# A change to a kernel

A Trainium2 kernel in raw Bass. Each change is traced through the code before it is run; then its result is given, and at the end why.

## The inputs

The reference program's inputs, by name, type and shape:

~~~text
L0_attn_x: float32 [8, 512, 128]
L0_attn_Wq: float32 [128, 128]
L0_attn_bq: float32 [128]
L0_attn_Wk: float32 [128, 128]
L0_attn_bk: float32 [128]
L0_attn_Wv: float32 [128, 128]
L0_attn_bv: float32 [128]
L0_attn_Wo: float32 [128, 128]
L0_attn_bo: float32 [128]
L0_ffn_W1: float32 [8, 128, 512]
L0_ffn_b1: float32 [8, 512]
L0_ffn_W2: float32 [8, 512, 128]
L0_ffn_b2: float32 [8, 128]
L0_ffn_Wr: float32 [128, 8]
L0_ffn_br: float32 [8]
L1_attn_Wq: float32 [128, 128]
L1_attn_Wk: float32 [128, 128]
L1_attn_Wv: float32 [128, 128]
L1_attn_Wo: float32 [128, 128]
L1_ffn_router_w: float32 [16, 128]
L1_ffn_router_b: float32 [16]
L1_ffn_w1: float32 [16, 128, 512]
L1_ffn_b1: float32 [16, 512]
L1_ffn_w2: float32 [16, 512, 128]
L1_ffn_b2: float32 [16, 128]
~~~

## The kernel

This version passes the check below. Parts that the changes do not touch are left out, as marked.

~~~python
from contextlib import ExitStack
import concourse.bass as bass
import numpy as np
from concourse import mybir
ALU = mybir.AluOpType
ACT = mybir.ActivationFunctionType
F32 = mybir.dt.float32
BF16 = mybir.dt.bfloat16
I32 = mybir.dt.int32
U32 = mybir.dt.uint32
AX_X = mybir.AxisListType.X
P = 128
D = 128
BATCHES, SEQ = 8, 512
TOKENS = BATCHES * SEQ
NT = TOKENS // P
GT = SEQ // P
NG = NT // GT
HEADS = 16
HD = D // HEADS
# ... lines 21 to 23 left out
CAPACITY = -(-5 * TOKENS * 2 // (4 * 16))
E0, S0 = 8, 2
E1, S1 = 16, CAPACITY // P
MOE = [dict(E=E0, S=S0, tiles=TOKENS * 2 // (S0 * P) + E0 - 1), dict(E=E1, S=S1, tiles=E1)]
assert CAPACITY == S1 * P
SLOTS = max(m["tiles"] * m["S"] * P for m in MOE)
PAIRS = 2 * TOKENS
REGION = TOKENS + S0 * P
SPARE = MOE[0]["tiles"] * S0 * P - PAIRS
ROW = D + 1
TAG = 65536.0
NEG = -3.0e38
WROW = FC * P + FC * D + FC + D
# ... lines 37 to 45 stand in the diff
def constant_layout():
    at, out = 0, {}
    for name, n in [("ident", P), ("before", P), ("ones", P), ("tokid", NT), ("eoff", E1),
                    ("region", E1), ("jtab", 16), ("tile", MOE[0]["tiles"]),
                    ("tilerow", MOE[0]["tiles"]),
                    ("trash", SLOTS // P), ("blockmask", D), ("headmask", HEADS),
                    ("rope_c", SEQ), ("rope_s", SEQ)]:
# ... lines 53 to 91 left out
def build(nc, x_in, cst_in, w_in, ex0_in, ex1_in, out):
# ... lines 93 to 96 left out
    with ctx:
        def sb(name, shape, dt=F32):
            return ctx.enter_context(nc.sbuf_tensor(name, shape, dt))
        def sem(name):
            return ctx.enter_context(nc.semaphore(name))
        X = sb("X", [P, NT, D])
# ... lines 103 to 109 left out
        XS = sb("XS", [P, 2, GT, D])
        XT = sb("XT", [P, 2, SEQ])
        PS = ctx.enter_context(nc.psum_tensor("PS", [P, 8 * 512], F32))
        def bank(n, a=0, b=512):
            return PS[:, 512 * n + a:512 * n + b]
# ... lines 115 to 117 left out
        def wt(name):
            a, n = WL[name]
            return WT[:, a:a + n]
        ident = cst("ident")
# ... lines 122 to 140 left out
        cv = Carver()
# ... lines 142 to 161 left out
        XP = cv([RING, S1, ROW])
        XPT = cv([PAIR, S1 * P])
        HT = cv([PAIR, FC, S1 * P])
        YS = cv([RING, S1, D])
# ... lines 166 to 179 stand in the diff
        OT = cv([SEQ])
        RD = cv([GT, 4])
        AO = cv([GT, D])
        AT = cv([SEQ])
        cv.at = at_weights
        QF = cv([2, 2, SEQ])
        QT = cv([2, SEQ])
        QR = cv([2, 2, SEQ])
        QP = cv([2, PARTS, 2, SEQ], BF16)
        assert cv.at <= at_main
        cv = Carver()
# ... lines 191 to 195 left out
        LKF = cv([2, GT, D])
        LV = cv([2, GT, D + 1])
        BD = cv([2, D + HEADS])
        LRD = cv([2, GT, HEADS])
        LDN = cv([2, GT, HEADS])
        LAO = cv([2, GT, D])
        LAT = cv([2, SEQ])
        ZERO = sb("ZERO", [P, S0, ROW])
        ones_bf = sb("ones_bf", [P, P], BF16)
        before_bf = sb("before_bf", [P, P], BF16)
# ... lines 206 to 213 stand in the diff
        s_dve, s_pool_chain = sem("dve_step"), sem("pool_step")
        s_var, s_sd = sem("variance_ready"), sem("deviation_ready")
        s_xs, s_tr, s_xt = sem("xs_ready"), sem("xs_transposed"), sem("xt_ready")
# ... lines 217 to 230 left out
        s_comb = sem("group_combined")
        s_out = sem("out_stored")
        s_proj, s_rope, s_rot = sem("projected"), sem("rope_read"), sem("qk_roped")
# ... lines 234 to 242 stand in the diff
        s_av, s_ot = sem("av_done"), sem("av_copied")
        s_tp, s_td = sem("av_transposed"), sem("av_normalised")
        s_ap, s_at, s_op, s_od = sem("ao_transposed"), sem("at_copied"), sem("wo_done"), sem("residual_done")
# ... lines 246 to 288 left out
        def _(sp):
            xs, n = x_in.rearrange("(t p) d -> p t d", p=P), NT // XCHUNKS
            for c in range(XCHUNKS):
                if c == 1:
                    sp.dma_start(CST[:, :], cst_in).then_inc(s_cst, 16)
                    sp.dma_start(WT[:, :], w_in).then_inc(s_wt, 16)
                sp.dma_start(X[:, n * c:n * c + n, :], xs[:, n * c:n * c + n, :]).then_inc(s_x[c], 16)
            sp.wait_ge(s_zero, 1)
            for e in range(E1):
                sp.dma_start(BUFS[1][e * REGION:e * REGION + CAPACITY, :].rearrange("(p r) c -> p r c", p=P),
                             ZERO[:, 0:1, :].to_broadcast((P, S1, ROW))).then_inc(s_cleared, 16)
# ... lines 300 to 307 stand in the diff
                if not (isinstance(i, int) and i == 0):
                    sp.wait_ge(s_comb, i * 2 + (f * NG + u - 1))
                for k in range(2):
                    sp.dma_start(YC[:, u, k], src[:, k, bass.ds(i * (2 * GT) + u * GT, GT), :])\
# ... lines 312 to 316 left out
            def moe(L):
# ... lines 318 to 321 left out
                S, tiles, ex = m["S"], m["tiles"], ex_in[SUBLAYERS[L] == FFN1]
# ... lines 323 to 333 left out
                def load(i, c):
                    tau, r = i * RING + c, c % RING
                    if S == S0:
                        row = sp.value_load(TS[0:1, bass.ds(tau, 1)], min_val=0, max_val=E0 * REGION + SPARE - S0 * P)
                        e = sp.value_load(ET[0:1, bass.ds(tau, 1)], min_val=0, max_val=E0 - 1)
                    else:
                        row, e = tau * REGION, tau
                    if not (isinstance(i, int) and i == 0 and c < RING):
                        sp.wait_ge(s_yc, T0 + tau - (RING - 1))
                    sp.dma_start(XP[:, r, 0:S, :], buf[bass.ds(row, S * P), :]
                                 .rearrange("(j p) c -> p j c", p=P)).then_inc(s_xp[r], 16)
                    sp.dma_start(WE[:, r, :], ex[bass.ds(e, 1)].rearrange("o p n -> p (o n)"))\
                      .then_inc(s_we[r], 16)
# ... lines 347 to 349 left out
                for i in range(0, whole):
                    for c in range(RING):
                        load(i, RING + c)
                for c in range(RING * (whole + 1), tiles):
                    load(0, c)
                for r in range(RING):
                    sp.wait_ge(s_yo[r], scattered0(f + 1, r))
                fetch(L, 0, 0)
                fetch(L, 0, 1)
# ... lines 359 to 417 stand in the diff
                elif kind == ATTN:
                    attention(L)
            L = len(SUBLAYERS) - 1
            res = out.rearrange("(t p) d -> p t d", p=P)
            def deliver(i, u):
                t0 = i * (2 * GT) + u * GT
                sp.wait_ge(s_comb, i * 2 + (NG * ffn_of(L) + u + 1))
                sp.dma_start(res[:, bass.ds(t0, GT), :], X[:, bass.ds(t0, GT), :]).then_inc(s_out, 16)
# ... lines 426 to 431 left out
            sp.wait_ge(s_out, 16 * NG)
        @block.gpsimd
        def _(pool):
# ... lines 435 to 438 left out
                S, tiles = m["S"], m["tiles"]
# ... lines 440 to 462 left out
            def attention(L):
                pool.wait_ge(s_comb, NG * (ffn_of(L) - 1) + 1)
                pool.memset(QS[64:STACK], 0.0).then_inc(s_fill, 1)
                pool.memset(KS[64:STACK], 1.0).then_inc(s_fill, 1)
                pool.wait_ge(s_fill, 2)
                for i in range(0, NG // 2):
                    for u in range(2):
                        pool.wait_ge(s_rope, i * 8 + (4 * u + 4))
                        pool.tensor_tensor(QF[:, u], QF[:, u], QT[:, :, :], ALU.add).then_inc(s_rot, 1)
                        pool.wait_ge(s_hi, i * 2 + u + 1)
# ... lines 473 to 488 stand in the diff
                elif kind == ATTN:
                    attention(L)
        @block.scalar
        def _(act):
            def deviation(L, i=None, u=0):
                if i is None and not fused(L):
# ... lines 495 to 500 left out
            def transposed_group(L, i, u):
                act.wait_ge(s_tr, i * 2 + (NG * L + u + 1))
                act.activation(XT[:, u, :], bank(u), ACT.Copy).then_inc(s_xt, 1)
            def moe(L):
                f = ffn_of(L)
                m, T0 = moe_of(f), TILES0[ffn_of(L)]
                S, tiles = m["S"], m["tiles"]
# ... lines 508 to 511 left out
                def rows(i, u, more=True):
# ... lines 513 to 541 left out
            def attention(L):
                deviation(L)
                def ahead(i, u):
                    deviation(L, i, u)
                    transposed_group(L, i, u)
                def split(i, u):
                    act.wait_ge(s_rot, i * 2 + (u + 1))
                    if not (isinstance(i, int) and i == 0):
                        act.wait_ge(s_qd[u], i * STORES)
                    act.activation(QP[:, u, 0], QF[:, u], ACT.Copy).then_inc(s_hi, 1)
                    act.wait_ge(s_r1, i * 2 + (u + 1))
                    act.activation(QP[:, u, 1], QR[:, u], ACT.Copy).then_inc(s_mid, 1)
                def step(i):
                    ahead(i, 1)
                    split(i, 0)
                    ahead(i + 1, 0)
                    split(i, 1)
                ahead(0, 0)
                step(0)
                for i in range(1, NG // 2 - 1):
                    step(i)
# ... lines 563 to 610 stand in the diff
                    n = i * 2 + (u + 1)
                    act.wait_ge(s_lq, n)
                    act.activation(LQE[:, u], bank(4), ACT.Exp).then_inc(s_lqe, 1)
                    act.wait_ge(s_lk, n)
                    if not (isinstance(i, int) and i == 0):
                        act.wait_ge(s_kv, n - 2)
                    act.activation(LV[:, u, :, 0:D],
                                   PS[:, 1024:2048].rearrange("p (a b) -> p a b", a=GT)[:, :, D:2 * D],
                                   ACT.Copy).then_inc(s_lv, 1)
# ... lines 620 to 622 left out
                def back(i, u):
                    n = i * 2 + (u + 1)
                    act.wait_ge(s_la, n)
                    act.activation(LAT[:, u], bank(7), ACT.Copy).then_inc(s_lat, 1)
# ... lines 627 to 650 left out
        def _(pe):
            pe.wait_ge(s_cst, 16)
            pe.wait_ge(s_wt, 16)
            def transpose_group(L, i, u):
                pe.wait_ge(s_xs, i * 2 + (NG * L + u + 1))
                for j in range(GT):
                    mm = pe.transpose(bank(u, P * j, P * j + P), XS[:, u, j, :], ident)
                mm.then_inc(s_tr, 1)
            def moe(L):
# ... lines 660 to 664 left out
                def logits(i, u):
# ... lines 666 to 668 left out
                    for j in range(GT):
                        mm = pe.matmul(bank(2 + u, E * j, E * j + E), XT[:, u, P * j:P * j + P], wr,
# ... lines 671 to 683 left out
                def step(i, u):
                    ranks(i, u)
                    if not (isinstance(i, int) and i == NG // 2 - 1 and u == 1):
                        logits(i + u, 1 - u)
                    if not (isinstance(i, int) and i == NG // 2 - 1):
                        transpose_group(L, i + 1, u)
# ... lines 690 to 704 left out
                def turn(i, c):
# ... lines 706 to 709 left out
                    for s in range(S):
                        mm = pe.transpose(bank(4, P * s, P * s + P), XP[:, r, s, 0:D], ident)
                    mm.then_inc(s_xpt, 1)
                def hidden(i, c):
# ... lines 714 to 716 left out
                    for q in range(FC):
                        if not (isinstance(i, int) and i == 0 and c == 0 and q < chunks_held(S)):
                            pe.wait_ge(s_g, tau * FC + (T0 * FC + q + 1 - chunks_held(S)))
                        for a in range(0, N, 512):
                            b = min(N, a + 512)
                            mm = pe.matmul(hidden_chunk(S, q)[:, a:b],
                                           WE[:, r, q * P:q * P + P], XPT[:, c % PAIR, a:b], start=True, stop=True)
                        mm.then_inc(s_h, 1)
                def outputs(i, c):
# ... lines 726 to 729 left out
                    for s in range(S):
                        for q in range(FC):
                            mm = pe.matmul(PS[:, 3072 + P * s:3072 + P * s + P], HT[:, c % PAIR, q, P * s:P * s + P],
# ... lines 733 to 738 left out
                def steps(i):
                    for c in range(1, RING + 1):
                        turn(i, c + 1)
                        hidden(i, c)
                        outputs(i, c - 1)
# ... lines 744 to 752 left out
            def attention(L):
                def front(i, u):
                    pe.wait_ge(s_xt, i * 2 + (NG * L + u + 1))
                    first = isinstance(i, int) and i == 0 and u == 0
                    for n, w in enumerate(("wq", "wqr", "wk", "wkr")):
                        if not first:
                            pe.wait_ge(s_rope, i * 8 + (4 * u + n - 3))
                        pe.matmul(bank(2 + n), wt(w), XT[:, u, :], start=True, stop=True).then_inc(s_proj, 1)
                    if not first:
                        pe.wait_ge(s_va, i * 2 + u)
                    for j in range(GT):
                        mm = pe.matmul(bank(6, P * j, P * j + P), XT[:, u, P * j:P * j + P], wt("wv"),
                                       start=True, stop=True)
                    mm.then_inc(s_proj, 1)
                def step(i):
                    front(i, 0)
                    transpose_group(L, i, 1)
                    front(i, 1)
                    transpose_group(L, i + 1, 0)
                transpose_group(L, 0, 0)
                step(0)
                for i in range(1, NG // 2 - 1):
                    step(i)
                front(NG // 2 - 1, 0)
# ... lines 777 to 890 stand in the diff
                    transpose_group(L, i, u)
                def f2(i, u):
                    n = i * 2 + (u + 1)
                    pe.wait_ge(s_xt, n + NG * L)
                    pe.matmul(bank(4), wt("lq"), XT[:, u, :], start=True, stop=True).then_inc(s_lq, 1)
                def f3(i, u):
# ... lines 897 to 900 left out
                    for j in range(GT):
                        mm = pe.matmul(KVb[:, j, :], XT[:, u, P * j:P * j + P], wt("lkv"), start=True, stop=True)
                    mm.then_inc(s_lk, 1)
                def b1(i, u):
# ... lines 905 to 908 left out
                    for j in range(GT):
                        mm = pe.matmul(bank(4, 0, D + 1), LKF[:, u, j, :], LV[:, u, j, :],
                                       start=(j == 0), stop=(j == GT - 1))
                    mm.then_inc(s_kv, 1)
                def b2(i, u):
                    n = i * 2 + (u + 1)
                    pe.wait_ge(s_bd, n)
                    for j in range(GT):
                        mm = pe.matmul(PS[:, 2560 + 256 * j:2560 + 256 * j + D + HEADS],
                                       LQF[:, u, P * j:P * j + P], BD[:, u, :], start=True, stop=True)
                    mm.then_inc(s_ln, 1)
                def b3(i, u):
                    n = i * 2 + (u + 1)
                    pe.wait_ge(s_lao, n)
                    for j in range(GT):
                        mm = pe.transpose(bank(7, P * j, P * j + P), LAO[:, u, j, :], ident)
                    mm.then_inc(s_la, 1)
                def b4(i, u):
                    n = i * 2 + (u + 1)
                    pe.wait_ge(s_lat, n)
                    for j in range(GT):
                        mm = pe.matmul(bank(7, P * j, P * j + P), LAT[:, u, P * j:P * j + P], wt("lo"),
# ... lines 931 to 968 left out
        def _(dve):
            chain = Chain(dve, s_dve)
            def group_stats(t0):
                for j in range(GT):
                    ins = dve.bn_stats(BST[:, bass.ds(t0 + j, 1), :].rearrange("p a b -> p (a b)"),
                                       X[:, bass.ds(t0 + j, 1), :].rearrange("p a b -> p (a b)"))
                return ins
# ... lines 976 to 1198 left out
            def attention(L):
# ... lines 1200 to 1205 left out
                def rope(i, u):
# ... lines 1207 to 1219 left out
                    dve.tensor_tensor(VA[:, bass.ds(i * (2 * GT) + GT * u, GT), :, 0:HD],
                                      bank(6).rearrange("p (t h d) -> p t h d", t=GT, h=HEADS),
                                      wt("bv").rearrange("p (h d) -> p h d", h=HEADS).unsqueeze(1)
                                      .to_broadcast((P, GT, HEADS, HD)), ALU.add).then_inc(s_va, 1)
                def step(i, u, i2, u2):
                    arrive(L, i2, u2, chain)
                    rope(i, u)
                    scale(L, i2, u2, chain)
                    norm(i2, u2)
# ... lines 1229 to 1232 left out
                chain(dve.memset(VA[:, :, :, HD:HD + 1], 1.0))
                step(0, 0, 0, 1)
                step(0, 1, 1, 0)
                for i in range(1, last):
                    step(i, 0, i, 1)
                    step(i, 1, i + 1, 0)
                step(last, 0, last, 1)
# ... lines 1240 to 1291 stand in the diff
                def f1(i, u):
                    if isinstance(i, int) and i == 0:
                        normalise(L, i, u)
                    else:
                        normalise(L, i, u, (s_tr, i * 2 + (NG * L + u - 1)))
                def f2(i, u, steps):
# ... lines 1298 to 1302 left out
                    dve.scalar_tensor_tensor(out=LQF[:, u], in0=bank(4), scalar=0.0, in1=LQM[:, u],
                                             op0=ALU.max, op1=ALU.add).then_inc(s_lqf, 1)
# ... lines 1305 to 1326 left out
                def b4(i, u, steps):
# ... lines 1328 to 1330 left out
                    xb = X[:, bass.ds(t0, GT), :]
# ... lines 1332 to 1361 left out
            dve.tensor_copy(before_bf[:, :], cst("before"))
            chain(dve.tensor_copy(ones_bf[:, :], cst("ones")))
            for L, kind in enumerate(SUBLAYERS):
                finish_stats(L)
                if kind in (FFN0, FFN1):
                    moe(L)
                elif kind == ATTN:
# ... lines 1369 to 1379 stand in the diff
    from concourse.bass_utils import run_bass_kernel_spmd as _run
    a = {k: np.asarray(v) for k, v in inputs.items()}
    turned = (np.arange(D) // HD) * HD + (np.arange(D) + HD // 2) % HD
# ... lines 1383 to 1421 left out
~~~

## The check

Each version is built for the chip and then run in the instruction-level simulator with its race detector on. The run must end, and the outputs must be finite and agree with the reference within bounds. A version can fail by a data race, a semaphore race, a deadlock, NaN or inf, wrong values, a read of memory that it has not written, or a refusal by the build. The simulator fills memory that was never written with NaN and refuses most reads of bytes that still belong to an earlier tile.

## Change 1, to the kernel above

~~~diff
--- before.py
+++ after.py
@@ -37,9 +37,15 @@
 FFN0, ATTN, FFN1, LINATTN = range(4)
 SUBLAYERS = [FFN0, ATTN, FFN0, FFN1, LINATTN, FFN1]
 PARTS = 3
-QK_ROWS = PARTS * PARTS * HD
+PRODUCTS = PARTS * PARTS
+QK_ROWS = PRODUCTS * HD
 STACK = 96
 M_ROW = QK_ROWS
+HALF = 64
+GROUPS = NG * 4
+QK_RING = 4
+HI_RING = 3
+AHEAD = 2
 XCHUNKS = 4
 RING = 4
 PAIR = 2
@@ -166,14 +172,15 @@
         IDF = cv([RING, 3, S1])
         ID = cv([RING, S1], U32)
         cv = Carver()
-        QS = cv([2, HEADS, SEQ], BF16)
-        KS = cv([2, HEADS, SEQ], BF16)
+        QS = cv([QK_RING, 4, SEQ], BF16)
+        KS = cv([QK_RING, 4, SEQ], BF16)
+        QH = cv([HI_RING, 2, SEQ], BF16)
+        KH = cv([HI_RING, 2, SEQ], BF16)
         at_weights = cv.at
         PT = cv([2, 4, GT, SEQ])
         at_main = cv.at
         VA = cv([NT, HEADS, HD + 1])
-        VB = cv([2, GT, HEADS, HD + 1])
-        MX = cv([HEADS, GT])
+        MX = cv([2, 4, GT])
         NMB = cv([4 * GT], BF16)
         NMF = cv([2, 4 * GT])
         NMT = cv([P], BF16)
@@ -206,8 +213,7 @@
         BUFS = [nc.dram_tensor("dispatched0", (E0 * REGION + SPARE, ROW), F32).ap(),
                 nc.dram_tensor("dispatched1", (E1 * REGION, ROW), F32).ap()]
         YK = nc.dram_tensor("expert_out", (PAIRS + SLOTS, D), F32).ap()
-        QKD = nc.dram_tensor("qk_parts", (BATCHES, 2, 2 * PARTS - 1, P, SEQ), BF16).ap()
-        ZD = nc.dram_tensor("zero_rows", (2, 4 * SEQ), BF16).ap()
+        QKD = nc.dram_tensor("qk_parts", (BATCHES, 2, PARTS, P, SEQ), BF16).ap()
         s_x = [sem(f"x_loaded{c}") for c in range(XCHUNKS)]
         s_cst, s_wt = sem("cst_loaded"), sem("weights_loaded")
         s_zero, s_cleared = sem("zeros_made"), sem("scratch_cleared")
@@ -234,9 +240,9 @@
         s_hi, s_r1, s_mid, s_lo = sem("hi_part"), sem("rest1"), sem("mid_part"), sem("lo_part")
         s_qd = [sem(f"qk_parts_stored{u}") for u in range(2)]
         s_va, s_fill = sem("v_copied"), sem("stack_filled")
-        s_vb = sem("v_batch_copied")
-        s_st = [[sem(f"stack_in{u}{g}") for g in range(4)] for u in range(2)]
-        s_nmi = [sem(f"max_rows_in{g}") for g in range(4)]
+        s_st = [sem(f"stack_in{r}") for r in range(QK_RING)]
+        s_hi_in = [sem(f"upper_stack_in{r}") for r in range(HI_RING)]
+        s_nmi = [sem(f"max_rows_in{r}") for r in range(QK_RING)]
         s_e, s_exp = sem("scores_done"), sem("exp_done")
         s_m, s_mr = sem("max_scores_done"), sem("max_done")
         s_nmf, s_nmp, s_nmt = sem("negmax_ready"), sem("negmax_transposed"), sem("negmax_copied")
@@ -300,8 +306,6 @@
             for a in range(E0 * REGION, E0 * REGION + SPARE, S0 * P):
                 sp.dma_start(BUFS[0][a:a + S0 * P, :].rearrange("(p r) c -> p r c", p=P),
                              ZERO[:, :, :]).then_inc(s_cleared, 16)
-            sp.dma_start(ZD.rearrange("a b -> (a b)").rearrange("(a b) -> a b", a=8),
-                         ZERO.rearrange("p a b -> p (a b)")[0:8, 0:256].bitcast(BF16)).then_inc(s_cleared, 16)
             def fetch(L, i, u):
                 f = ffn_of(L)
                 src = YK[0:PAIRS, :].rearrange("(k t p) c -> p k t c", k=2, p=P)
@@ -359,59 +363,56 @@
                 if L + 1 < len(SUBLAYERS) and not fused(L + 1):
                     fetches(L)
             def attention(L):
-                def store(b, u):
+                def store(b):
                     sp.wait_ge(s_lo, b + 1)
-                    for w, a, n in ((0, 0, PARTS), (1, 0, PARTS), (1, PARTS, PARTS - 1)):
-                        sp.dma_start(QKD[bass.ds(b, 1), w, a:a + n].rearrange("o a r t -> r (o a) t"),
-                                     QP[:, u, 0:n, w, :]).then_inc(s_qd[u], 16)
-                def load(b, par, g):
-                    hs = slice(4 * g, 4 * g + 4)
+                    u = b % 2
+                    for w in range(2):
+                        sp.dma_start(QKD[b, w].rearrange("a r t -> r a t"), QP[:, u, :, w, :]).then_inc(s_qd[u], 16)
+                def load(G):
+                    b, g, r, z = G // 4, G % 4, G % QK_RING, G % HI_RING
+                    q, k = [QKD[b, w].rearrange("a (d h) t -> (a d) (h t)", h=HEADS) for w in range(2)]
+                    own = slice(4 * g * SEQ, 4 * (g + 1) * SEQ)
+                    upper = slice((4 * g + 2) * SEQ, 4 * (g + 1) * SEQ)
                     n = PARTS * HD
-                    q, k = [QKD[bass.ds(b, 1), w].rearrange("o a (d h) t -> (o a d) (h t)", h=HEADS)
-                            [:, 4 * g * SEQ:4 * (g + 1) * SEQ] for w in range(2)]
-                    for turn in range(PARTS):
-                        sp.dma_start(QS[turn * n:turn * n + n, par, hs, :].rearrange("r h t -> r (h t)"),
-                                     q[0:n]).then_inc(s_st[par][g], 16)
-                        sp.dma_start(KS[turn * n:turn * n + n, par, hs, :].rearrange("r h t -> r (h t)"),
-                                     k[turn * HD:turn * HD + n]).then_inc(s_st[par][g], 16)
-                    sp.dma_start(QS[M_ROW:M_ROW + 2, par, hs, :],
-                                 ZD.rearrange("a (h t) -> a h t", h=4)).then_inc(s_st[par][g], 16)
-                pieces = [(b, g) for b in range(2) for g in range(4)]
+                    def again(rows, times):
+                        return rows.unsqueeze(0).to_broadcast((times, rows.shape[0], rows.shape[1]))
+                    if G >= HI_RING:
+                        sp.wait_ge(s_m, 8 * (G - HI_RING) + 8)
+                    if G >= QK_RING:
+                        sp.wait_ge(s_e, 16 * (G - QK_RING) + 16)
+                    sp.dma_start(QS[0:QK_ROWS, r].rearrange("r h t -> r (h t)"), again(q[0:n, own], PARTS))\
+                      .then_inc(s_st[r], 16)
+                    sp.dma_start(QH[HALF:HALF + 2 * n, z].rearrange("r h t -> r (h t)"), again(q[0:n, upper], 2))\
+                      .then_inc(s_hi_in[z], 16)
+                    sp.dma_start(QH[HALF + 2 * n:P, z].rearrange("r h t -> r (h t)"), q[0:HALF - 2 * n, upper])\
+                      .then_inc(s_hi_in[z], 16)
+                    for part in range(PARTS):
+                        rows, times = k[HD * part:HD * part + HD], min(PARTS, (HALF - n * part) // HD)
+                        sp.dma_start(KS[n * part:n * part + n, r].rearrange("r h t -> r (h t)"),
+                                     again(rows[:, own], PARTS)).then_inc(s_st[r], 16)
+                        sp.dma_start(KH[HALF + n * part:HALF + n * part + HD * times, z].rearrange("r h t -> r (h t)"),
+                                     again(rows[:, upper], times)).then_inc(s_hi_in[z], 16)
                 sp.wait_ge(s_fill, 2)
                 for n in range(NG):
                     if n + 2 < NG:
                         fetch(L - 1, n // 2 + 1, n % 2)
-                    store(n, n % 2)
-                    for b, g in pieces[:0 if n < 2 else 2]:
-                        if g == 0:
-                            sp.wait_ge(s_qd[b], STORES * (n // 2 + (n % 2 >= b)))
-                        load(b, b, g)
-                        pieces.remove((b, g))
-                sp.wait_ge(s_qd[0], STORES * NG // 2)
-                sp.wait_ge(s_qd[1], STORES * NG // 2)
-                def iteration(i, par, lo, hi):
-                    for g in range(4):
-                        gg = g - 1 if g else 3
-                        has = (i >= 0 if g == 0 else i + 1 < NG) if lo else True
-                        if has and not (lo and g == 0 and i >= NG):
-                            bb = i if g == 0 else i + 1
-                            pp = par if g == 0 else 1 - par
-                            sp.wait_ge(s_nmt, bb * 4 + gg + 1)
-                            for k in range(2):
-                                sp.dma_start(
-                                    QS[M_ROW + k:M_ROW + k + 1, pp, 4 * gg:4 * gg + 4, :]
-                                    .rearrange("o h (a t) -> o (h a) t", t=P),
-                                    NMT[16 * k:16 * k + 16, :]).then_inc(s_nmi[gg], 16)
-                        if (not lo) or (0 <= i and i + 2 < NG):
-                            sp.wait_ge(s_e, i * 64 + 16 * g + 16)
-                            load(i + 2, par, g)
-                iteration(-1, 1, True, True)
-                iteration(0, 0, True, True)
-                for i in range(0, (LOOP_HI - 3) // 2):
-                    iteration(i * 2 + 1, 1, False, False)
-                    iteration(i * 2 + 2, 0, False, False)
-                for i in range(LOOP_HI - 2, NG + 1):
-                    iteration(i, i % 2, True, True)
+                    store(n)
+                    if n == 2:
+                        sp.wait_ge(s_qd[0], STORES)
+                        for G in range(HI_RING):
+                            load(G)
+                for G in range(-1, GROUPS):
+                    H = G + 3
+                    if HI_RING <= H < GROUPS:
+                        if H % 4 == 0:
+                            sp.wait_ge(s_qd[H // 4 % 2], STORES * (H // 8 + 1))
+                        load(H)
+                    if G + 1 < GROUPS:
+                        r = (G + 1) % QK_RING
+                        sp.wait_ge(s_nmt, G + 2)
+                        for k in range(2):
+                            sp.dma_start(QS[M_ROW + k:M_ROW + k + 1, r].rearrange("o h (a t) -> o (h a) t", t=P),
+                                         NMT[16 * k:16 * k + 16, :]).then_inc(s_nmi[r], 16)
             for L, kind in enumerate(SUBLAYERS):
                 if kind in (FFN0, FFN1):
                     moe(L)
@@ -473,16 +474,6 @@
                         pool.tensor_tensor(QR[:, u], QF[:, u], QP[:, u, 0], ALU.subtract).then_inc(s_r1, 1)
                         pool.wait_ge(s_mid, i * 2 + u + 1)
                         pool.tensor_tensor(QP[:, u, 2], QR[:, u], QP[:, u, 1], ALU.subtract).then_inc(s_lo, 1)
-                def values(i, par, wait):
-                    if wait:
-                        pool.wait_ge(s_av, i * 4)
-                    pool.tensor_copy(VB[:, 1 - par], VA[:, bass.ds(i * GT + GT, GT)]).then_inc(s_vb, 1)
-                pool.wait_ge(s_va, NG)
-                values(-1, 1, False)
-                values(0, 0, False)
-                for i in range(0, (LOOP_HI - 1) // 2):
-                    values(i * 2 + 1, 1, True)
-                    values(i * 2 + 2, 0, True)
             for L, kind in enumerate(SUBLAYERS):
                 if kind in (FFN0, FFN1):
                     moe(L)
@@ -563,48 +554,36 @@
                 ahead(NG // 2 - 1, 1)
                 split(NG // 2 - 1, 0)
                 split(NG // 2 - 1, 1)
-                def iteration(i, par, peeled):
-                    has_m = not peeled or i + 1 < NG
-                    has_e = not peeled or 0 <= i < NG
-                    for s in range(HEADS):
-                        g, j = s // 4, s % 4
-                        if has_e:
-                            exp(i, par, s, 0)
-                            exp(i, par, s, 1)
-                        if j == 0 and (not peeled or 0 <= 4 * i + g - 2 < 4 * NG):
-                            G = i * 4 + (g - 2)
-                            act.wait_ge(s_av, G + 1)
-                            if not (peeled and 4 * i + g - 2 == 0):
-                                act.wait_ge(s_tp, G)
-                            act.activation(OT[:, :], bank(6), ACT.Copy).then_inc(s_ot, 1)
-                        if j == 3:
-                            b, gg = (i, 3) if g == 0 else (i + 1, g - 1)
-                            if not peeled or (0 <= b < NG):
-                                act.wait_ge(s_nmp, b * 4 + gg + 1)
-                                if not (peeled and b == 0 and gg == 0):
-                                    bb, g2 = (b, gg - 1) if gg else (b - 1, 3)
-                                    act.wait_ge(s_nmi[g2], bb * 32 + 32)
-                                act.activation(NMT[0:32, :], bank(7, 0, P)[0:32, :], ACT.Copy).then_inc(s_nmt, 1)
-                        if s == 8 and (not peeled or 0 <= i - 1 < NG):
-                            act.wait_ge(s_ap, i)
-                            act.activation(AT[:, :], bank(7), ACT.Copy).then_inc(s_at, 1)
-                        if has_e:
-                            exp(i, par, s, 2)
-                            exp(i, par, s, 3)
-                def exp(i, par, s, k):
-                    g, j = s // 4, s % 4
-                    act.wait_ge(s_e, i * 64 + (4 * s + k + 1))
-                    if k == 0 and j == 0 and not (isinstance(i, int) and 4 * i + g < 2):
-                        act.wait_ge(s_av, i * 4 + g - 1)
-                    act.activation(PT[:, g % 2, j, k, :], bank(4 + k % 2),
+                def exp(G, j, k):
+                    act.wait_ge(s_e, 16 * G + 4 * j + k + 1)
+                    if k == 0 and j == 0 and G >= 2:
+                        act.wait_ge(s_av, G - 1)
+                    act.activation(PT[:, G % 2, j, k, :], bank(4 + k % 2),
                                    ACT.Exp, scale=float(1.0 / np.sqrt(HD))).then_inc(s_exp, 1)
-                iteration(-1, 1, True)
-                iteration(0, 0, True)
-                for i in range(0, (LOOP_HI - 1) // 2):
-                    iteration(i * 2 + 1, 1, False)
-                    iteration(i * 2 + 2, 0, False)
-                for i in range(LOOP_HI, NG + 1):
-                    iteration(i, i % 2, True)
+                def step(G, j):
+                    has_e = 0 <= G < GROUPS
+                    if j == 0 and G >= 6 and G % 4 == 2:
+                        act.wait_ge(s_ap, G // 4)
+                        act.activation(AT[:, :], bank(7), ACT.Copy).then_inc(s_at, 1)
+                    if has_e:
+                        exp(G, j, 0)
+                        exp(G, j, 1)
+                    if j == 0 and 0 <= G - 2 < GROUPS:
+                        act.wait_ge(s_av, G - 1)
+                        if G > 2:
+                            act.wait_ge(s_tp, G - 2)
+                        act.activation(OT[:, :], bank(6), ACT.Copy).then_inc(s_ot, 1)
+                    if j == 1 and 0 <= G + 1 < GROUPS:
+                        act.wait_ge(s_nmp, G + 2)
+                        if G >= 0:
+                            act.wait_ge(s_nmi[G % QK_RING], 32 * (G // QK_RING + 1))
+                        act.activation(NMT[0:32, :], bank(7, 0, P)[0:32, :], ACT.Copy).then_inc(s_nmt, 1)
+                    if has_e:
+                        exp(G, j, 2)
+                        exp(G, j, 3)
+                for G in range(-AHEAD, GROUPS + 3):
+                    for j in range(4):
+                        step(G, j)
             def linear(L):
                 deviation(L)
                 def front(i, u):
@@ -777,114 +756,96 @@
                 transpose_group(L, NG // 2 - 1, 1)
                 front(NG // 2 - 1, 1)
                 pe.wait_ge(s_va, NG + 1)
-                def iteration(i, par, peeled):
-                    has_m = not peeled or i + 1 < NG
-                    has_e = not peeled or 0 <= i < NG
-                    for s in range(HEADS):
-                        g, j = s // 4, s % 4
-                        if has_e and j == 0:
-                            pe.wait_ge(s_nmi[g], i * 32 + 32)
-                        if has_e:
-                            scores(i, par, s, 0)
-                            scores(i, par, s, 1)
-                        if has_m:
-                            if j == 0:
-                                pe.wait_ge(s_st[1 - par][g], half(i, 1, par) * LOADS)
-                            maxima(i, par, s, 0)
-                        has_w = not peeled or 0 <= 4 * i + g - 1 < 4 * NG
-                        if has_w:
-                            weigh(i, par, g, j, peeled)
-                        if has_e:
-                            scores(i, par, s, 2)
-                            scores(i, par, s, 3)
-                        if has_m:
-                            maxima(i, par, s, 1)
-                        misc(i, par, s, peeled)
-                def half(i, ahead, par):
-                    if isinstance(i, int):
-                        return (i + ahead) // 2 + 1
-                    return HALF[0] + (1 if (par == 1 and ahead == 1) else 0)
-                def scores(i, par, s, k):
-                    if not (isinstance(i, int) and i == 0 and s == 0 and k < 2):
-                        pe.wait_ge(s_exp, i * 64 + (4 * s + k - 1))
-                    pe.matmul(bank(4 + k % 2), KS[0:STACK, par, s, P * k:P * k + P], QS[0:STACK, par, s, :],
+                def scores(G, j, k):
+                    if G > 0 or j > 0 or k >= 2:
+                        pe.wait_ge(s_exp, 16 * G + 4 * j + k - 1)
+                    pe.matmul(bank(4 + k % 2), KS[0:STACK, G % QK_RING, j, P * k:P * k + P], QS[0:STACK, G % QK_RING, j, :],
                               start=True, stop=True).then_inc(s_e, 1)
-                def maxima(i, par, s, w):
-                    if not (isinstance(i, int) and i == -1 and s == 0):
-                        pe.wait_ge(s_mr, i * 32 + (32 + 2 * s + w - 1))
-                    for a in range(2 * w, 2 * w + 2):
-                        mm = pe.matmul(bank(a), QS[0:STACK, 1 - par, s, P * a:P * a + P], KS[0:STACK, 1 - par, s, :],
-                                       start=True, stop=True)
-                    mm.then_inc(s_m, 1)
-                def weigh(i, par, g, k, peeled):
-                    gg = (g - 1) % 4
-                    vpar = par if g else 1 - par
+                def maxima(G, j, w):
+                    n = 2 * j + w
+                    head, a, r, z = n // GT, n % GT, G % QK_RING, G % HI_RING
+                    if 8 * G + n >= 2:
+                        pe.wait_ge(s_mr, 8 * G + n - 1)
+                    pe.matmul(bank(2 * w), QS[0:HALF, r, head, P * a:P * a + P], KS[0:HALF, r, head, :],
+                              start=True, stop=True)
+                    pe.matmul(bank(2 * w + 1), QH[HALF:P, z, head, P * a:P * a + P], KH[HALF:P, z, head, :],
+                              start=True, stop=True).then_inc(s_m, 1)
+                def weigh(G, k):
                     if k == 0:
-                        pe.wait_ge(s_exp, i * 64 + 16 * g)
-                        if not (peeled and 4 * i + g - 1 == 0):
-                            pe.wait_ge(s_ot, i * 4 + g - 1)
-                        if g == 1:
-                            pe.wait_ge(s_vb, i + 1)
+                        pe.wait_ge(s_exp, 16 * G + 16)
+                        if G > 0:
+                            pe.wait_ge(s_ot, G)
                     for j in range(4):
-                        h = 4 * gg + j
-                        mm = pe.matmul(bank(6)[32 * j:32 * j + HD + 1, :], VB[:, vpar, k, h, :],
-                                       PT[:, gg % 2, j, k, :], start=(k == 0), stop=(k == GT - 1))
+                        mm = pe.matmul(bank(6)[32 * j:32 * j + HD + 1, :], VA[:, G // 4 * GT + k, G % 4 * 4 + j, :],
+                                       PT[:, G % 2, j, k, :], start=(k == 0), stop=(k == GT - 1))
                     if k == GT - 1:
                         mm.then_inc(s_av, 1)
-                def misc(i, par, s, peeled):
-                    g, j = s // 4, s % 4
-                    def earlier(what, n):
-                        n_int = n if isinstance(n, int) else None
-                        if n_int is None or n_int > 0:
-                            pe.wait_ge(what, n)
-                    def clamp(n, top):
-                        return max(0, min(n, top)) if isinstance(n, int) else n
-                    if j == 1:
-                        if peeled and not 0 <= 4 * i + g - 2 < 4 * NG:
-                            return
-                        G = i * 4 + (g - 2)
-                        earlier(s_nmt, clamp(i * 4 + g + 3, 4 * NG))
-                        earlier(s_td, G)
-                        if g == 2:
-                            earlier(s_at, clamp(i, NG))
-                        if g == 3:
-                            earlier(s_od, clamp(i, NG))
-                        pe.wait_ge(s_ot, G + 1)
-                        for a in range(GT):
-                            mm = pe.transpose(bank(7, P * a, P * a + P), OT[:, P * a:P * a + P], ident)
-                        mm.then_inc(s_tp, 1)
-                    if j == 2:
-                        b, gg = (i, 3) if g == 0 else (i + 1, g - 1)
-                        if peeled and not 0 <= b < NG:
-                            return
-                        earlier(s_td, clamp(i * 4 + (g - 1), 4 * NG))
-                        earlier(s_nmt, b * 4 + gg)
-                        pe.wait_ge(s_nmf, b * 4 + gg + 1)
-                        pe.transpose(bank(7, 0, P)[0:32, :], NMF.rearrange("p a b -> p (a b)"), ident)\
-                            .then_inc(s_nmp, 1)
-                    if s in (7, 11) and (not peeled or 0 <= i - 1 < NG):
-                        earlier(s_nmt, clamp(i * 4 + g + 4, 4 * NG))
-                        earlier(s_td, clamp(i * 4 + (g - 1), 4 * NG))
-                        if s == 7:
-                            for a in range(GT):
-                                mm = pe.transpose(bank(7, P * a, P * a + P), AO[:, a, :], ident)
-                            mm.then_inc(s_ap, 1)
+                def negmax(G):
+                    pe.wait_ge(s_nmf, G + 1)
+                    pe.transpose(bank(7, 0, P)[0:32, :], NMF.rearrange("p a b -> p (a b)"), ident)\
+                        .then_inc(s_nmp, 1)
+                def turn_values(G):
+                    pe.wait_ge(s_ot, G + 1)
+                    for a in range(GT):
+                        mm = pe.transpose(bank(7, P * a, P * a + P), OT[:, P * a:P * a + P], ident)
+                    mm.then_inc(s_tp, 1)
+                def turn_out(b):
+                    pe.wait_ge(s_td, 4 * b + 4)
+                    for a in range(GT):
+                        mm = pe.transpose(bank(7, P * a, P * a + P), AO[:, a, :], ident)
+                    mm.then_inc(s_ap, 1)
+                def project(b):
+                    pe.wait_ge(s_at, b + 1)
+                    for a in range(GT):
+                        mm = pe.matmul(bank(7, P * a, P * a + P), AT[:, P * a:P * a + P], wt("wo"),
+                                       start=True, stop=True)
+                    mm.then_inc(s_op, 1)
+                def step(G, j):
+                    b, g = G // 4, G % 4
+                    has_e, has_m, has_w = 0 <= G < GROUPS, G + AHEAD < GROUPS, 0 <= G - 1 < GROUPS
+                    if has_e:
+                        if j == 0:
+                            pe.wait_ge(s_nmi[G % QK_RING], 32 * (G // QK_RING + 1))
+                        scores(G, j, 0)
+                        scores(G, j, 1)
+                    if has_m:
+                        H = G + AHEAD
+                        if j == 0:
+                            pe.wait_ge(s_st[H % QK_RING], LOADS * (H // QK_RING + 1))
+                            pe.wait_ge(s_hi_in[H % HI_RING], HI_LOADS * (H // HI_RING + 1))
+                        maxima(H, j, 0)
+                    if has_w:
+                        weigh(G - 1, j)
+                    if has_m:
+                        maxima(G + AHEAD, j, 1)
+                    if has_e:
+                        scores(G, j, 2)
+                        scores(G, j, 3)
+                    if j == 0 and 0 <= G + 1 < GROUPS:
+                        if G >= 2:
+                            pe.wait_ge(s_td, G - 2)
+                        if g == 2 and b >= 1:
+                            pe.wait_ge(s_at, b)
+                        if g == 3 and b >= 1:
+                            pe.wait_ge(s_od, b)
+                        negmax(G + 1)
+                    if j == 1 and 0 <= G - 2 < GROUPS:
+                        if G + 1 < GROUPS:
+                            pe.wait_ge(s_nmt, G + 2)
                         else:
-                            pe.wait_ge(s_at, i)
-                            for a in range(GT):
-                                mm = pe.matmul(bank(7, P * a, P * a + P), AT[:, P * a:P * a + P], wt("wo"),
-                                               start=True, stop=True)
-                            mm.then_inc(s_op, 1)
-                HALF = [0]
-                iteration(-1, 1, True)
-                iteration(0, 0, True)
-                for i in range(0, (LOOP_HI - 1) // 2):
-                    HALF[0] = i + 1
-                    iteration(i * 2 + 1, 1, False)
-                    HALF[0] = i + 2
-                    iteration(i * 2 + 2, 0, False)
-                for i in range(LOOP_HI, NG + 1):
-                    iteration(i, i % 2, True)
+                            pe.wait_ge(s_td, G - 2)
+                        if g == 3 and b >= 1:
+                            pe.wait_ge(s_od, b)
+                        turn_values(G - 2)
+                    if j == 3 and g == 1 and 1 <= b <= NG:
+                        turn_out(b - 1)
+                    if j == 3 and g == 2 and 1 <= b <= NG:
+                        if G - 2 < GROUPS:
+                            pe.wait_ge(s_td, G - 1)
+                        project(b - 1)
+                for G in range(-AHEAD, GROUPS + 3):
+                    for j in range(4):
+                        step(G, j)
             def linear(L):
                 KVb = PS[:, 1024:2048].rearrange("p (a b) -> p a b", a=GT)
                 def f1(i, u):
@@ -1240,52 +1201,54 @@
                 rope(last, 1)
                 dve.wait_ge(s_va, NG)
                 dve.memset(bank(6), 0.0).then_inc(s_va, 1)
-                def iteration(i, par, peeled, steps):
-                    has_m = not peeled or i + 1 < NG
-                    for s in range(HEADS):
-                        g, j = s // 4, s % 4
-                        if j == 2 and (not peeled or 0 <= 4 * i + g - 2 < 4 * NG):
-                            G = i * 4 + (g - 2)
-                            gg = (g - 2) % 4
-                            sums = bank(7).rearrange("p (a h r) -> p a h r", a=GT, h=4)
-                            dve.wait_ge(s_tp, G + 1)
-                            steps(dve.reciprocal(RD[:, :, :], sums[:, :, :, HD]))
-                            if gg == 0 and not (peeled and 4 * i + g - 2 < 4):
-                                dve.wait_ge(s_ap, i)
-                            dve.tensor_tensor(AO.rearrange("p a (h d) -> p a h d", h=HEADS)[:, :, 4 * gg:4 * gg + 4, :],
-                                              sums[:, :, :, 0:HD],
-                                              RD.unsqueeze(3).to_broadcast((P, GT, 4, HD)), ALU.mult)\
-                               .then_inc(s_td, 1)
-                        if s == 12 and (not peeled or 0 <= i - 1 < NG):
-                            dve.wait_ge(s_op, i)
-                            xb = X[:, bass.ds(i * GT - GT, GT), :]
-                            steps(dve.tensor_tensor(xb, bank(7).rearrange("p (a b) -> p a b", a=GT), xb, ALU.add))
-                            dve.tensor_tensor(xb, xb, wt("bo").unsqueeze(1).to_broadcast((P, GT, D)), ALU.add)\
-                               .then_inc(s_od, 1)
-                            dve.wait_ge(s_od, i)
-                            steps(group_stats(i * GT - GT))
-                        if has_m:
-                            for w in range(2):
-                                dve.wait_ge(s_m, i * 32 + (32 + 2 * s + w + 1))
-                                dve.tensor_reduce(MX[:, s, 2 * w:2 * w + 2],
-                                                  PS[:, 1024 * w:1024 * w + 1024].rearrange("p (a b) -> p a b", a=2),
-                                                  AX_X, ALU.max).then_inc(s_mr, 1)
-                            if j == 3:
-                                mx = MX[:, 4 * g:4 * g + 4, :].rearrange("p a b -> p (a b)")
-                                dve.wait_ge(s_mr, i * 32 + (32 + 2 * s + 2))
-                                if not (peeled and i == -1 and g == 0):
-                                    dve.wait_ge(s_nmp, i * 4 + 4 + g)
-                                steps(dve.tensor_scalar(NMB[:, :], mx, -1.0, None, ALU.mult))
-                                steps(dve.tensor_copy(NMF[:, 0, :], NMB[:, :]))
-                                dve.scalar_tensor_tensor(out=NMF[:, 1, :], in0=mx, scalar=-1.0, in1=NMB[:, :],
-                                                         op0=ALU.mult, op1=ALU.subtract).then_inc(s_nmf, 1)
-                iteration(-1, 1, True, chain)
-                iteration(0, 0, True, chain)
-                for i in range(0, (LOOP_HI - 1) // 2):
-                    iteration(i * 2 + 1, 1, False, chain)
-                    iteration(i * 2 + 2, 0, False, chain)
-                for i in range(LOOP_HI, NG + 1):
-                    iteration(i, i % 2, True, chain)
+                def maxima(G, j, w):
+                    n = 2 * j + w
+                    head, a = n // GT, n % GT
+                    dve.wait_ge(s_m, 8 * G + n + 1)
+                    dve.tensor_reduce(MX[:, G % 2, head:4:2, a],
+                                      PS[:, 1024 * w:1024 * w + 1024].rearrange("p (a b) -> p a b", a=2),
+                                      AX_X, ALU.max).then_inc(s_mr, 1)
+                def negmax(G):
+                    mx = MX[:, G % 2].rearrange("p a b -> p (a b)")
+                    dve.wait_ge(s_mr, 8 * G + 8)
+                    if G > 0:
+                        dve.wait_ge(s_nmp, G)
+                    chain(dve.tensor_scalar(NMB[:, :], mx, -1.0, None, ALU.mult))
+                    chain(dve.tensor_copy(NMF[:, 0, :], NMB[:, :]))
+                    dve.scalar_tensor_tensor(out=NMF[:, 1, :], in0=mx, scalar=-1.0, in1=NMB[:, :],
+                                             op0=ALU.mult, op1=ALU.subtract).then_inc(s_nmf, 1)
+                def normalised(G):
+                    gg = G % 4
+                    sums = bank(7).rearrange("p (a h r) -> p a h r", a=GT, h=4)
+                    dve.wait_ge(s_tp, G + 1)
+                    chain(dve.reciprocal(RD[:, :, :], sums[:, :, :, HD]))
+                    if gg == 0 and G >= 4:
+                        dve.wait_ge(s_ap, G // 4)
+                    dve.tensor_tensor(AO.rearrange("p a (h d) -> p a h d", h=HEADS)[:, :, 4 * gg:4 * gg + 4, :],
+                                      sums[:, :, :, 0:HD],
+                                      RD.unsqueeze(3).to_broadcast((P, GT, 4, HD)), ALU.mult)\
+                       .then_inc(s_td, 1)
+                def residual(b):
+                    dve.wait_ge(s_op, b + 1)
+                    xb = X[:, b * GT:b * GT + GT, :]
+                    chain(dve.tensor_tensor(xb, bank(7).rearrange("p (a b) -> p a b", a=GT), xb, ALU.add))
+                    dve.tensor_tensor(xb, xb, wt("bo").unsqueeze(1).to_broadcast((P, GT, D)), ALU.add)\
+                       .then_inc(s_od, 1)
+                    dve.wait_ge(s_od, b + 1)
+                    chain(group_stats(b * GT))
+                for G in range(-AHEAD, GROUPS + 3):
+                    b, g = G // 4, G % 4
+                    for j in range(4):
+                        if G + AHEAD < GROUPS:
+                            maxima(G + AHEAD, j, 0)
+                        if j == 2 and 0 <= G - 2 < GROUPS:
+                            normalised(G - 2)
+                        if G + AHEAD < GROUPS:
+                            maxima(G + AHEAD, j, 1)
+                        if j == 3 and G + AHEAD < GROUPS:
+                            negmax(G + AHEAD)
+                        if j == 3 and g == 2 and 1 <= b <= NG:
+                            residual(b - 1)
                 dve.wait_ge(s_od, NG)
             def linear(L):
                 KVb = PS[:, 1024:2048].rearrange("p (a b) -> p a b", a=GT)
@@ -1369,11 +1332,11 @@
                     attention(L)
                 else:
                     linear(L)
-CLEARED = 16 * (E1 + SPARE // (S0 * P) + 1)
-LOOP_HI = NG - 1
-STORES = 16 * 3
+CLEARED = 16 * (E1 + SPARE // (S0 * P))
+STORES = 16 * 2
 FUSED = (ATTN, FFN1)
-LOADS = 16 * (2 * PARTS + 1)
+LOADS = 16 * (1 + PARTS)
+HI_LOADS = 16 * (2 + PARTS)
 def kernel(**inputs):
     import concourse.bacc as _bacc
     from concourse import mybir as _mybir
~~~

### Trace

1. Hunks in order.
- Constants: PRODUCTS=9, QK_ROWS=72 as before, HALF=64, GROUPS=8*4=32, QK_RING=4, HI_RING=3, AHEAD=2.
- Carver: QS and KS become [4,4,512] bf16; QH and KH [3,2,512] are new; VB goes; MX is [2,4,4]. PT and the overlaid QF..QP move down.
- DRAM: QKD has 3 parts and ZD goes.
- Semaphores: s_vb goes; s_st and s_nmi are per ring slot; s_hi_in is new.
- SP: the ZD clear goes; store, load and the group loop are rewritten.
- Pool: values() goes.
- ACT, PE, DVE: loops per group G from -2 to 34. Banks: maxima 0-3, scores 4-5, AV 6, shared 7.
- Counts: STORES=32, LOADS=64, HI_LOADS=80, CLEARED one DMA less.

2. Counts. The printed clears are one per expert plus one per spare block, so CLEARED losing one matches the lost ZD store. store(b) issues 2 DMAs, 32. load(G) posts one QS and three KS increments, 64, and two QH plus three KH, 80. All three match.

3. Operand contents. QS rows 24*turn+8*a+d hold q part a. KS rows 24*part+8*rep+d hold k part `part`. That gives all nine products. In QKD, the step of `a` is 128*512=65536, and eight d steps of 8192 also make 65536, so "(a d)" merges. QH is 24+24+16 rows. KH has times 3, 3, min(3,16//8)=2, so 64 rows. Only k2*q2 is missing from the maximum, and a shift need not be exact since the same value enters numerator and denominator. A destination [72,2048] against a source [3,24,2048] holds equal element counts; the NMT DMA has the same kind of difference in shape, and dim 0 of the SBUF side is the partitions.

4. Are all rows written before reading? Scores read rows 0:96. The memsets `QS[64:STACK]` and `KS[64:STACK]` cover every slot, loads rewrite 0-71, and NMT goes to 72-73. KS 72-95 stays 1.0 and QS 74-95 stays 0. SP has `sp.wait_ge(s_fill, 2)` ahead of the loads. Maxima read 0:64 and 64:128 only, so stale rows 72-73 no longer matter, and the zero rows are not missed.

5. MX. Bank 2w holds head n//4 and bank 2w+1 head n//4+2. `head:4:2` picks heads {0,2} or {1,3}, with column a. For n=5: head 1, a=1, banks 2 and 3. The flattened order is (head, a), as the NMT DMA expects. The two maxima matmuls use different row tiles but different banks, and PE completes matmuls in program order, so one increment covers both.

6. Ring reuse. load(4) waits s_m>=16 and s_e>=16: maxima(1) and scores(0) done. load(31) waits s_m>=232, s_e>=448. Slot 0 of s_st reaches 128 only after PE has passed 64. s_hi_in and s_nmi behave alike. Could load(4) starve PE? nmi(1) and load(3) are issued before it, and scores(0) needs only nmi(0), so it advances. In general load(G+2) waits for maxima(G-1) and scores(G-2), both earlier in PE order.

7. Bank 7, middle trip G=6. ACT copies AT after s_ap>=1. PE negmax(7) waits s_td>=4 and s_at>=1; turn_values(4) waits s_nmt>=8; project(0) waits s_td>=5. At G=7 negmax(8) waits s_od>=1. Last trips: turn_values(31) at G=33 waits s_td>=31; turn_out(7) waits s_td>=32; project(7) at G=34 waits s_at>=8, met by `G // 4` = 8 on ACT. No cycle appears: DVE normalised(G-2) at j=2 needs the turn at j=1, and residual comes after project.

8. Bank 6, PT, OT. weigh(G) waits s_exp>=16G+16 and s_ot>=G. exp(G) waits s_av>=G-1, so PT slot G%2 is free of weigh(G-2). OT waits s_tp>=G-2. VA is read directly, and PE's `pe.wait_ge(s_va, NG + 1)` covers its writes. Closed.

9. Early load at n=2: `sp.wait_ge(s_qd[0], STORES)` runs with store(2) already issued on the same semaphore. Could store(2)'s increments fill the 32? store(2) waits s_lo>=3, which follows split(1,0), whose `act.wait_ge(s_qd[u], i * STORES)` demanded 32 first. Store(0) had therefore landed. The same chain covers later counts: s_qd[0]>=64 at H=8 is met only by stores 0 and 2.

10. Lifetime of the overlay. The carver is set back to at_weights for QF, QT, QR, QP, so they share bytes with PT. Offsets: QF 0-8191, QT 8192-12287, QR 12288-20479, QP 20480-32767. PT slot 0 is bytes 0-32767. exp(0,2,2) writes at (2*4+2)*2048=20480, the first byte of QP's slot u=0; j=3 reaches slot 1. The last readers of QP are store(6) and store(7), DMAs that post to s_qd[0] and s_qd[1].

11. Who orders those DMA reads before the exps? The removed lines were `sp.wait_ge(s_qd[0], STORES * NG // 2)` and its twin, placed before any NMT row was sent. Remaining waits: ACT split asks at most 3*32=96, which covers batches up to 5. SP asks 128 on s_qd[0] only at H=24 (G=21) and 128 on s_qd[1] at H=28 (G=25). exp(0) needs only s_e, which needs s_nmi[0]>=32, which needs load(0)'s products and s_nmt>=1. load(0..2) wait only for batch 0. So no semaphore of store(6) or store(7) is seen before ACT writes PT slot 0.

12. Does queue order rescue it? The NMT DMA of G=0 is issued from SP after store(7). The Trainium skill's DMA page says completion is not FIFO per issuing engine, that the ordering an author has is the completion semaphore, and that only within one queue of one SDMA engine is an earlier descriptor's read finished when a later one completes. Both DMAs could use 16 engines (128 partitions; 16 rows), so on silicon the reads may well be over; a checker that orders by semaphores has no such edge. In time, part of maxima(2) lies between, so values would most likely come out right.

13. Remaining places. VA now starts at 45056+65536=110592, a region the front phase did not write before; the layout of the expert and combine buffers is in left-out lines, so nothing is concluded. Pool now leaves attention early for the next layer, and its waits there are left out too.

14. Weighing. Arithmetic, counts, rings and bank 7 hold. The one fault found is the write-after-read on QP's bytes: ACT's `PT[:, G % 2, j, k, :]` for G=0 against the reads of store(6) and store(7), with no semaphore path since the two full waits are gone. It exists in the ordering on every schedule, though it may hide if DMA queue order is honoured. The forecast is a data race, with a pass possible if same-queue order counts.

Verdict before the run: it fails with a data race (chance of passing: 40 in 100).

### Result

The version passed the check.

## Why change 1 passed

A near version failed with a data race:

~~~text
PsumBankConflict: PSUM bank conflict (core 0): PE WRITE(PS) and the earlier Activation READ(PS) both use PSUM bank 7, partitions 0-31, and nothing orders them: the earlier instruction is Activation instruction #324 and engine PE is only synchronized with Activation instructions through #323.
Prior Instruction I-6008 : ACT Activation wait:S[ao_transposed]>=1 out=[dt.float32@arena_set+33432:[[40320, 128], [1, 512]]] in=[dt.float32@PS_set+3584:[[4096, 128], [1, 512]], 0, 1, 0] func=ActivationFunctionType.Copy  update:S[at_copied]++1
[cut]
~~~

From that version to this one (the hunks that bear on the fault; 2 others are left out):

~~~diff
--- before.py
+++ after.py
@@ -563,8 +563,11 @@
                 def step(G, j):
                     has_e = 0 <= G < GROUPS
+                    if j == 0 and G >= 6 and G % 4 == 2:
+                        act.wait_ge(s_ap, G // 4)
+                        act.activation(AT[:, :], bank(7), ACT.Copy).then_inc(s_at, 1)
                     if has_e:
                         exp(G, j, 0)
                         exp(G, j, 1)
-                    if j == 0 and 0 <= G - 2:
+                    if j == 0 and 0 <= G - 2 < GROUPS:
                         act.wait_ge(s_av, G - 1)
                         if G > 2:
@@ -576,7 +579,4 @@
                             act.wait_ge(s_nmi[G % QK_RING], 32 * (G // QK_RING + 1))
                         act.activation(NMT[0:32, :], bank(7, 0, P)[0:32, :], ACT.Copy).then_inc(s_nmt, 1)
-                    if j == 0 and G >= 6 and G % 4 == 2:
-                        act.wait_ge(s_ap, G // 4)
-                        act.activation(AT[:, :], bank(7), ACT.Copy).then_inc(s_at, 1)
                     if has_e:
                         exp(G, j, 2)
@@ -825,5 +825,7 @@
                         if G >= 2:
                             pe.wait_ge(s_td, G - 2)
-                        if G % 4 == 3 and b >= 1:
+                        if g == 2 and b >= 1:
+                            pe.wait_ge(s_at, b)
+                        if g == 3 and b >= 1:
                             pe.wait_ge(s_od, b)
                         negmax(G + 1)
~~~

The tightest place is bank 7, shared by PE's transposes and projection, ACT's copies and DVE's reads. At G=5, j=3, `turn_out(0)` fills it. ACT's `AT` copy reads it after `s_ap` reaches 1, and at G=6, j=0, `negmax(7)` overwrites partitions 0-31. This version keeps them apart with `if g == 2 and b >= 1: pe.wait_ge(s_at, b)`. It also moves the `AT` copy ahead of the exps and the `OT` copy of that step, so PE's earlier waits on `s_ot` (5, in `weigh(5, 0)`) and `s_exp` (97, in `scores(6, 0, 2)`) already cover the copy.

The near version had no such wait, and its `AT` copy came after the `OT` copy, so `s_ot` 5 did not cover it. Before `negmax(7)` its PE asked only for `s_td` 4 and, inside `negmax`, `s_nmf` 8. Its message names the ACT copy that waits for ao_transposed>=1 and updates at_copied, with PE synchronized only through #323, one short of that copy's #324. Partitions 0-31 fit `negmax(7)`, which is the next PE write of bank 7 after `turn_out(0)` and so the likely PE writer. The PSUM skill page gives the rule: two engines on one bank and quadrant need a semaphore, and the chip does not arbitrate.

The PT/QP overlap also holds. `exp(0, ...)` follows scores that wait `s_nmi[0]`>=32, filled by NMT DMAs issued on SP's queue after `store(7)`. Both kinds have a slowest dim of 128 or 16, so k=16. The DMA page says that within one queue of one engine a later completion implies the earlier read has finished. The pass fits that, though it does not show which rule the checker uses.

The trace in hindsight. Step 12 went wrong, and step 14 carried its error into the verdict as a fault "on every schedule". Step 11 found, correctly, that no wait on `s_qd` covers `store(6)` and `store(7)` before `PT` is written. Step 12 then declared that "a checker that orders by semaphores has no such edge", which was assumed.

The hazard is a write after a DMA's read. For that the page it cited gives the guarantee, since a later descriptor's completion on the same engine's queue means the earlier one has finished reading. The printed shapes settle the rest: `store` moves 128 partitions, and the NMT DMA has a slowest dim of 16 on both sides, so both use all 16 engines. The full 32 on `s_nmi[0]` therefore covers every engine.

Step 7 quoted the wait `s_at>=1` before `negmax(7)`, one of the two changes that order this pair, but did not name the pair as the riskiest ordering or mention the place of the `AT` copy in ACT's order. The only second risk named, the overlay, is no fault in this version.

To carry over. When a completion wait on a DMA that reads SBUF is removed, check whether the overwriter waits for the full count of a later DMA on the same queue using the same engines; that covers the earlier read. In a shared PSUM bank, match each overwrite with a wait on every other engine's last reader.
